# A change to a kernel

A Trainium2 kernel in raw Bass. Each change is traced through the code before it is run; then its result is given, and at the end why.

## The inputs

From the reference program:

~~~python
kernel_name = 'mk_recurrent_d1_jaxref_r8_bffde0'
_drawn_inputs = setup_inputs
def setup_inputs(seed: int=0):
    np.random.seed(seed)
    _w = jnp.asarray
    def _L0_attn_setup():
        import jax, jax.numpy as jnp
        import numpy as np
        from jax.scipy.special import logsumexp
        B, L, E = (2, 128, 128)
        H, D = (8, 64)
        N_ITERS = 20
        key = jax.random.key(seed)
        ks = jax.random.split(key, 5)
        s_in = 1.0 / np.sqrt(E)
        s_out = 1.0 / np.sqrt(H * D)
        return {'x': jax.random.normal(ks[0], (B, L, E), jnp.float32), 'Wq': jax.random.normal(ks[1], (E, H * D), jnp.float32) * s_in, 'bq': jnp.zeros((H * D,), jnp.float32), 'Wk': jax.random.normal(ks[2], (E, H * D), jnp.float32) * s_in, 'bk': jnp.zeros((H * D,), jnp.float32), 'Wv': jax.random.normal(ks[3], (E, H * D), jnp.float32) * s_in, 'bv': jnp.zeros((H * D,), jnp.float32), 'Wo': jax.random.normal(ks[4], (H * D, E), jnp.float32) * s_out, 'bo': jnp.zeros((E,), jnp.float32)}
    _L0_attn_in = _L0_attn_setup()
    def _L0_ffn_setup():
        import jax, jax.numpy as jnp
        import numpy as np
        B, N, D = (4, 256, 128)
        SPARSITY = 0.01
        key = jax.random.key(seed)
        k1, k2, k3 = jax.random.split(key, 3)
        x = jax.random.normal(k1, (B, N, D), dtype=jnp.float32)
        spatial = jax.random.normal(k2, (D, D), dtype=jnp.float32) * 0.02
        freq = jnp.fft.fft(spatial, axis=-1)
        k = int(D * SPARSITY)
        mag = jnp.abs(freq)
        kth = jax.lax.top_k(mag, k)[0][:, -1:]
        w_sparse = jnp.where(mag >= kth, freq, 0.0 + 0j)
        bias = jax.random.normal(k3, (D,), dtype=jnp.float32) * 0.01
        return {'x': x, 'w_freq_real': jnp.real(w_sparse).astype(jnp.float32), 'w_freq_imag': jnp.imag(w_sparse).astype(jnp.float32), 'bias': bias}
    _L0_ffn_in = _L0_ffn_setup()
    _d = {'L0_attn_x': _L0_attn_in['x'], 'L0_attn_Wq': _L0_attn_in['Wq'], 'L0_attn_bq': _L0_attn_in['bq'], 'L0_attn_Wk': _L0_attn_in['Wk'], 'L0_attn_bk': _L0_attn_in['bk'], 'L0_attn_Wv': _L0_attn_in['Wv'], 'L0_attn_bv': _L0_attn_in['bv'], 'L0_attn_Wo': _L0_attn_in['Wo'], 'L0_attn_bo': _L0_attn_in['bo'], 'L0_ffn_w_freq_real': _L0_ffn_in['w_freq_real'], 'L0_ffn_w_freq_imag': _L0_ffn_in['w_freq_imag'], 'L0_ffn_bias': _L0_ffn_in['bias']}
    _x0 = _d['L0_attn_x']
    _d['L0_attn_x'] = jax.random.normal(jax.random.fold_in(jax.random.key(seed), 1), (2, 1024, 128), dtype=_x0.dtype)
    del _x0
    return _d
def setup_inputs(seed=0):
    import zlib
    import numpy as np
    out = dict(_drawn_inputs(seed))
    spreads = {'L0_attn_bq': (0.0, 0.8),
     'L0_attn_bk': (0.0, 0.8),
     'L0_attn_bv': (0.0, 0.342),
     'L0_attn_bo': (0.0, 0.351)}
    factors = {'L0_ffn_bias': 8.0}
    for name, (base, spread) in spreads.items():
        noise = np.random.default_rng([zlib.crc32(name.encode()), seed]).standard_normal(out[name].shape)
        drawn = base * np.exp(spread * noise) if base else spread * noise
        out[name] = jnp.asarray(drawn.astype(out[name].dtype))
    for name, factor in factors.items():
        out[name] = (out[name] * factor).astype(out[name].dtype)
    return out
~~~

## The kernel

This version passes the check below. Parts that the changes do not touch are left out, as marked.

~~~python
from contextlib import ExitStack
import math
import concourse.bass as bass
from concourse import mybir
F32 = mybir.dt.float32
F16 = mybir.dt.float16
BF16 = mybir.dt.bfloat16
ACT = mybir.ActivationFunctionType
ALU = mybir.AluOpType
AX = mybir.AxisListType
P = 128
B, L, E = 2, 1024, 128
H, D = 8, 64
NT = L // P
NM = B * H
ITERS = 20
HALF = ITERS // 2
EPS = 1e-5
SCALE = 1.0 / math.sqrt(D)
SHIFT = 14 * math.log(2.0)
G = 4
GW = P // G
HALF_L = L // 2
A_ROW = D
def high_halves(ap):
    return ap.bitcast(BF16)[:, 1::2]
def prologue(nc, x, wq, bq, wk, bk, wv, bv, w_re, w_im, f_bias, dft_cos, dft_sin, q_hi, q_lo, k_hi, k_lo, v_dram, g_dram):
    T = B * NT
    with ExitStack() as ctx:
        def sb(name, shape, dt=F32):
            return ctx.enter_context(nc.sbuf_tensor(name, shape, dt))
        def sem(name):
            return ctx.enter_context(nc.semaphore(name))
        x_sb = sb("p_x", [P, T, E])
# ... lines 35 to 44 left out
        ident = sb("p_id", [P, P])
# ... lines 46 to 52 left out
        ps = [ctx.enter_context(nc.psum_tensor(f"p_ps{i}", [P, 512], F32)) for i in range(8)]
        x_in, w_in, c_in = sem("x_in"), sem("w_in"), sem("c_in")
        const_ready, ln_step, var_ready, std_ready = sem("const_ready"), sem("ln_step"), sem("var_ready"), sem("std_ready")
        tr_done, tr_copied = sem("tr_done"), sem("tr_copied")
        mm_done, hi_done, lo_done = sem("mm_done"), sem("hi_done"), sem("lo_done")
        f_done, f_copied = sem("f_done"), sem("f_copied")
        v_mm, v_done, y_mm, y_done, sig_done, g_done = (sem(n) for n in ("v_mm", "v_done", "y_mm", "y_done", "sig_done", "g_done"))
        written = sem("written")
        block = ctx.enter_context(nc.Block())
        QK = [(n, pair, c) for pair in range(H // 2) for n in "qk" for c in range(B * L // 512)]
        N_QK = len(QK)
        @block.sync
        def _(sp):
            sp.dma_start(x_sb[:, :, :], x.rearrange("b (t p) e -> p (b t) e", p=P)).then_inc(x_in, 16)
            for dst, src in ((dc, dft_cos), (ds_, dft_sin), (wr, w_re), (wi, w_im)):
                sp.dma_start(dst[:, :], src).then_inc(c_in, 16)
            for dst, src in ((wq_sb, wq), (wk_sb, wk), (wv_sb, wv)):
                sp.dma_start(dst[:, :], src).then_inc(w_in, 16)
            for dst, src in ((bq_sb, bq), (bk_sb, bk)):
                sp.dma_start(dst[:, :], src.rearrange("(c p) -> p c", p=P), allow_slow_non_contiguous=True).then_inc(w_in, 16)
            sp.dma_start(bv_sb[:, :], bv.rearrange("(a n) -> a n", a=1).partition_broadcast(P)).then_inc(w_in, 16)
            sp.dma_start(fb_sb[:, :], f_bias.rearrange("(a n) -> a n", a=1).partition_broadcast(P)).then_inc(w_in, 16)
            n_out = 0
            for i, (n, pair, c) in enumerate(QK):
                if c % 2 == 0:
                    continue
                b = c // 2
                sp.wait_ge(hi_done, i + 1)
                sp.wait_ge(lo_done, i + 1)
                m = b * H + 2 * pair
                for src, dst in ((hi[n], q_hi if n == "q" else k_hi), (lo[n], q_lo if n == "q" else k_lo)):
                    sp.dma_start(dst[m:m + 2].rearrange("m d t -> (m d) t"), src[:, pair, b * L:(b + 1) * L]).then_inc(written, 16)
                    n_out += 1
            for t in range(T):
                sp.wait_ge(v_done, t + 1)
                b, tb = t // NT, t % NT
                sp.dma_start(v_dram[b * H:(b + 1) * H, :, tb, :].rearrange("h p d -> p h d"),
                             v_sb[:, t, :].rearrange("p (h d) -> p h d", h=H)).then_inc(written, 16)
                n_out += 1
            sp.wait_ge(g_done, 1)
            sp.dma_start(g_dram, y[:, :, :]).then_inc(written, 16)
            sp.wait_ge(written, 16 * (n_out + 1))
        @block.gpsimd
        def _(pool):
            nc.gpsimd.memset(eps[:, :], EPS).then_inc(const_ready, 1)
            nc.gpsimd.memset(ident[:, :], 0.0).then_inc(const_ready, 1)
            pool.wait_ge(const_ready, 2)
            nc.gpsimd.affine_select(out=ident[:, :], in_=ident[:, :], compare_op=ALU.not_equal, fill=1.0,
                                    base=0, pattern=[[-1, P]], channel_multiplier=1).then_inc(const_ready, 1)
            pool.wait_ge(c_in, 64)
            nc.gpsimd.tensor_scalar(neg_ds[:, :], ds_[:, :], -1.0, None, ALU.mult).then_inc(const_ready, 1)
# ... lines 104 to 106 left out
            def step(ins):
                n[0] += 1
                ins.then_inc(ln_step, 1)
                dve.wait_ge(ln_step, n[0])
            def over(ap):
                return ap.unsqueeze(2).broadcast_to([P, T, E])
# ... lines 113 to 143 left out
        def _(act):
            act.wait_ge(var_ready, 1)
            act.wait_ge(const_ready, 1)
            nc.scalar.activation(var[:, :], var[:, :], ACT.Sqrt, bias=eps[:, 0:1], scale=1.0 / E).then_inc(std_ready, 1)
            act.wait_ge(w_in, 16 * 7)
            for i, (n, pair, c) in enumerate(QK):
                act.wait_ge(mm_done, i + 1)
                bias = (bq_sb if n == "q" else bk_sb)[:, pair:pair + 1]
                nc.scalar.activation(hi[n][:, pair, c * 512:(c + 1) * 512], ps[i % 4][:, :], ACT.Identity, bias=bias).then_inc(hi_done, 1)
            act.wait_ge(y_done, T // 4)
            nc.scalar.activation(sig[:, :, :], y[:, :, :], ACT.Sigmoid).then_inc(sig_done, 1)
        @block.tensor
        def _(pe):
            pe.wait_ge(const_ready, 3)
            pe.wait_ge(std_ready, 1)
            pe.wait_ge(ln_step, 6)
            for c in range(T // 4):
                for j in range(4):
                    last = nc.tensor.transpose(ps[c][:, j * P:(j + 1) * P], x_sb[:, 4 * c + j, :], ident[:, :])
                last.then_inc(tr_done, 1)
            pe.wait_ge(tr_copied, T // 4)
            pe.wait_ge(w_in, 16 * 7)
            for i, (n, pair, c) in enumerate(QK):
                if i >= 4:
                    pe.wait_ge(lo_done, i - 3)
                w = (wq_sb if n == "q" else wk_sb)[:, pair * P:(pair + 1) * P]
                nc.tensor.matmul(ps[i % 4][:, :], w, xT[:, c * 512:(c + 1) * 512], start=True, stop=True).then_inc(mm_done, 1)
            pe.wait_ge(c_in, 64)
            pe.wait_ge(const_ready, 4)
            nc.tensor.matmul(ps[4][:, 0:P], wr[:, :], dc[:, :], start=True, stop=False)
            nc.tensor.matmul(ps[4][:, 0:P], wi[:, :], ds_[:, :], start=False, stop=True).then_inc(f_done, 1)
            nc.tensor.matmul(ps[5][:, 0:P], wi[:, :], dc[:, :], start=True, stop=False)
            nc.tensor.matmul(ps[5][:, 0:P], wr[:, :], neg_ds[:, :], start=False, stop=True).then_inc(f_done, 1)
            pe.wait_ge(f_copied, 2)
            nc.tensor.matmul(ps[6][:, 0:P], ar[:, :], dc[:, :], start=True, stop=False)
            nc.tensor.matmul(ps[6][:, 0:P], ai[:, :], neg_ds[:, :], start=False, stop=True).then_inc(f_done, 1)
            for t in range(T):
                pe.wait_ge(lo_done, N_QK)
                if t >= 4:
                    pe.wait_ge(v_done, t - 3)
                nc.tensor.matmul(ps[t % 4][:, :], xT[:, t * P:(t + 1) * P], wv_sb[:, :], start=True, stop=True).then_inc(v_mm, 1)
            pe.wait_ge(f_copied, 3)
            for c in range(T // 4):
                if c >= 2:
                    pe.wait_ge(y_done, c - 1)
                for j in range(4):
                    t = 4 * c + j
                    last = nc.tensor.matmul(ps[4 + c % 2][:, j * P:(j + 1) * P], xT[:, t * P:(t + 1) * P], meff[:, :],
                                            start=True, stop=True)
                last.then_inc(y_mm, 1)
def sinkhorn(nc, q_hi, q_lo, k_hi, k_lo, v_dram, o_dram):
    with ExitStack() as ctx:
        def sb(name, shape, dt=F32):
            return ctx.enter_context(nc.sbuf_tensor(name, shape, dt))
        def sem(name):
            return ctx.enter_context(nc.semaphore(name))
        k_jp = [sb(f"k_jp{s}", [P, NT, 2, L], F16) for s in range(3)]
        k_ip = [sb(f"k_ip{s}", [P, 2, NT, L], F16) for s in range(3)]
# ... lines 202 to 207 left out
        ident = sb("ident", [P, P], F16)
        neg_max = sb("neg_max", [P, NT], F16)
        ps_mv = {r: ctx.enter_context(nc.psum_tensor(f"ps_{r}", [P, 512], F32)) for r in "XY"}
        ps_log = [ctx.enter_context(nc.psum_tensor(f"ps_log{i}", [P, 2, 512], F32)) for i in range(2)]
        ps_row = ctx.enter_context(nc.psum_tensor("ps_row", [P, 2, 512], F32))
        init, ident_zero = sem("init"), sem("ident_zero")
        qk_in, v_in, o_out = sem("qk_in"), sem("v_in"), sem("o_out")
# ... lines 215 to 223 left out
        w_step, w_copied, w_ready = sem("w_step"), sem("w_copied"), sem("w_ready")
        av_mm, av_sum = sem("av_mm"), sem("av_sum")
        o_ready = sem("o_ready")
        block = ctx.enter_context(nc.Block())
        def o_stage(s):
            return k_ip[s][:, 0, 0, :].bitcast(F32)
        def k_stage(s, buf):
            width = P // 2
            at = (NT - 2 + buf) * width
            return k_ip[s][:, :, :, :].rearrange("p h t n -> p (h t) n").bitcast(F32)[:, :, at:at + width]
        def vec3(s, side):
            return vec[s, side][:, :].rearrange("p (t c) -> p t c", c=3)
        def maxima(s, t):
            return vec3(slot(s + 1), "v")[:, t, 1]
        def vec_bf(s, side):
            return vec[s, side][:, :].bitcast(BF16).rearrange("p (t c two) -> p t c two", c=3, two=2)[:, :, :, 1]
        def slot(m_mod):
            return m_mod % 3
        def count(role, R, it, half):
            first = 2 * HALF * (R - 1) if role == "X" else 2 * HALF * R
            return first + 2 * it + half
        def role_slot(role, s):
            return slot(s + 2) if role == "X" else slot(s)
        def wait(eng, semaphore, value):
            if not isinstance(value, int) or value > 0:
                eng.wait_ge(semaphore, value)
        def rounds(eng, one_round):
            one_round(-1, 2, False, False, True, False)
            one_round(0, 0, False, True, True, False)
            one_round(1, 1, True, True, True, False)
            with eng.Fori(0, 4) as t:
                for c in range(3):
                    one_round(t * 3 + (2 + c), (2 + c) % 3, True, True, True, True)
            one_round(14, 14 % 3, True, True, True, True)
            one_round(15, 0, True, True, False, True)
            one_round(16, 1, True, False, False, True)
            one_round(17, 2, False, False, False, True)
        @block.tensor
        def _(pe):
            def product(role, R, s, it, half):
                n = count(role, R, it, half)
                ms = role_slot(role, s)
# ... lines 266 to 296 left out
            def column_logits(m, t, buf):
                pe.wait_ge(row_ready, m + 1)
                pe.wait_ge(lo_done, 2 + NT * m + t - 1)
                for f in range(2):
                    cols = slice(f * HALF_L, (f + 1) * HALF_L)
                    nc.tensor.matmul(ps_log[buf][:, f, :], k_main[:, bass.ts(t, P)], q_main[:, cols], start=True, stop=False)
                    last = nc.tensor.matmul(ps_log[buf][:, f, :], k_ext[0:A_ROW + 1, bass.ts(t, P)], q_ext[0:A_ROW + 1, cols],
                                            start=False, stop=True)
                last.then_inc(log_ready, 1)
            def shifts_as_row(m):
                pe.wait_ge(neg_ready, (NT + 1) * m + 1)
                for t in range(NT):
                    last = nc.tensor.matmul(ps_row[A_ROW:A_ROW + 1, t // 4, (t % 4) * P:(t % 4 + 1) * P], neg_max[:, t:t + 1],
                                            ident[:, :], start=True, stop=True)
                last.then_inc(row_ps, 1)
            def values(R, s, c):
                if c == 0:
# ... lines 314 to 317 left out
                for i in range(2):
                    for t in range(NT):
                        for h in range(2):
                            last = nc.tensor.matmul(ps_row[:, c % 2, i * 3 * D:(i + 1) * 3 * D],
                                                    k[:, t, h, (2 * c + i) * P:(2 * c + i + 1) * P],
                                                    vals_bf[:, :, t * D:(t + 1) * D],
                                                    start=(t == 0 and h == 0), stop=(t == NT - 1 and h == 1))
                last.then_inc(av_mm, 1)
            pe.wait_ge(init, INIT)
            def one_round(R, s, has_x, has_y, builds, finishes):
                m = R + 1
                def step(it, after=lambda slot_no: None):
                    for half in range(2):
                        if has_x:
                            product("X", R, s, it, half)
                        after(2 * half)
                        if has_y:
                            product("Y", R, s, it, half)
                        after(2 * half + 1)
                def between(it, n):
                    at = 4 * it + n
                    if finishes and at in VALUES_AT:
                        values(R, s, VALUES_AT.index(at))
                    if builds and at in ROWS_AT:
                        for t in (0, 1):
                            row_logits(m, 2 * ROWS_AT.index(at) + t, t)
                    if builds and at == SHIFT_AT:
                        shifts_as_row(m)
                for it in range(BUILD_IT):
                    step(it, lambda n: between(it, n))
                if builds:
                    with pe.Fori(0, NT // 2) as i:
                        for j in range(2):
                            step(i * 2 + (BUILD_IT + j), lambda n: column_logits(m, i * 2 + j, j) if n == 0 else None)
                elif has_x or has_y:
                    with pe.Fori(BUILD_IT, HALF) as it:
                        step(it)
            rounds(pe, one_round)
        @block.vector
        def _(dve):
            for r in "XY":
                nc.vector.memset(ps_mv[r][:, :], 0.0).then_inc(rows_done, 1)
            nc.vector.memset(k_ext[A_ROW:A_ROW + 1, :], 1.0).then_inc(lo_done, 2)
            def split(s, side, semaphore, n):
                v, bf = vec3(s, side), vec_bf(s, side)
                nc.vector.tensor_tensor(v[:, :, 1], v[:, :, 0], bf[:, :, 0], ALU.subtract).then_inc(semaphore, 1)
                dve.wait_ge(semaphore, n + 1)
                return nc.vector.tensor_tensor(v[:, :, 2], v[:, :, 1], bf[:, :, 1], ALU.subtract)
            def factor(role, R, s, it, half):
                n = count(role, R, it, half)
                side = "u" if half == 0 else "v"
# ... lines 369 to 376 left out
                dve.wait_ge(chain[role], done + 1)
                nc.vector.tensor_copy(tiles[low, 0, :, 3:6], tiles[high, 1, :, 0:3]).then_inc(chain[role], 1)
                nc.vector.tensor_copy(tiles[high, 0, :, 3:6], tiles[low, 1, :, 0:3]).then_inc(chain[role], 1)
                dve.wait_ge(chain[role], done + 3)
                nc.vector.reduce_sum(v[:, :, 1], tiles[:, 0, :, 0:6], axis=AX.X).then_inc(chain[role], 1)
                dve.wait_ge(chain[role], done + 4)
                nc.vector.reciprocal(v[:, :, 0], v[:, :, 1]).then_inc(chain[role], 1)
                dve.wait_ge(chain[role], done + 5)
                split(ms, side, chain[role], done + 5).then_inc(vec_ready[role], 1)
            def row_max(m, s, t, buf):
                dve.wait_ge(log_ready, 2 * NT * m + t + 1)
                nc.vector.reduce_max(maxima(s, bass.ds(t, 1)), ps_log[buf][:, :, :], axis=AX.XY).then_inc(rows_done, 1)
            def negate_rows(m, s):
                dve.wait_ge(rows_done, 2 + NT * m + NT)
                nc.vector.tensor_scalar(neg_max[:, :], maxima(s, slice(None)), -1.0, None, ALU.mult).then_inc(neg_ready, 1)
            def column_max(m, s, t, buf):
                col = bass.ts(t, 1)
                dve.wait_ge(log_ready, 2 * NT * m + NT + t + 1)
                nc.vector.reduce_max(maxima(s, col), ps_log[buf][:, :, :], axis=AX.XY).then_inc(max_step, 1)
                dve.wait_ge(max_step, NT * m + t + 1)
                nc.vector.tensor_scalar(neg_max[:, col], maxima(s, col), -1.0, None, ALU.mult).then_inc(neg_ready, 1)
                dve.wait_ge(neg_ready, (NT + 1) * m + t + 2)
                nc.vector.tensor_scalar(maxima(s, col), neg_max[:, col], SCALE, SHIFT, ALU.mult, ALU.add).then_inc(bias_ready, 1)
            def sum_values(R, s, c):
                o = o_stage(slot(s + 1)).rearrange("p (t d) -> p t d", d=D)
                dve.wait_ge(av_mm, 4 * (R - 2) + c + 1)
                nc.vector.reduce_sum(o[:, 2 * c:2 * c + 2, :],
                                     ps_row[:, c % 2, 0:6 * D].rearrange("p (i c d) -> p i d c", i=2, c=3),
                                     axis=AX.X).then_inc(av_sum, 1)
            def one_round(R, s, has_x, has_y, builds, finishes):
                m = R + 1
                def step(it, after=lambda slot_no: None):
                    for half in range(2):
                        if has_x:
                            factor("X", R, s, it, half)
                        after(2 * half)
                        if has_y:
                            factor("Y", R, s, it, half)
                        after(2 * half + 1)
                def between(it, n):
                    at = 4 * it + n
                    if finishes and at in VALUES_AT:
                        sum_values(R, s, VALUES_AT.index(at))
                    if builds and at in ROWS_AT:
                        for t in (0, 1):
                            row_max(m, s, 2 * ROWS_AT.index(at) + t, t)
                        if at == ROWS_AT[-1]:
                            negate_rows(m, s)
                    if finishes and at == SHIFT_AT:
                        dve.wait_ge(o_ready, R - 1)
                for it in range(BUILD_IT):
                    step(it, lambda n: between(it, n))
                if builds:
                    with dve.Fori(0, NT // 2) as i:
                        for j in range(2):
                            step(i * 2 + (BUILD_IT + j), lambda n: column_max(m, s, i * 2 + j, j) if n == 0 else None)
                    dve.wait_ge(v0_exp, m + 1)
                    split(slot(s + 1), "v", v0_step, m).then_inc(v0_ready, 1)
                elif has_x or has_y:
                    with dve.Fori(BUILD_IT, HALF) as it:
                        step(it)
            rounds(dve, one_round)
        @block.scalar
        def _(act):
            def exponentials(m, s, t, buf):
                k = k_jp[slot(s + 1)]
                logits = ps_log[buf][:, :, :].rearrange("p f n -> p (f n)")
                bias = maxima(s, bass.ds(t, 1))
                act.wait_ge(lo_done, 2 + NT * m + t - 1)
                act.wait_ge(bias_ready, NT * m + t + 1)
                nc.scalar.activation(k[:, bass.ds(t, 1), 0, :], logits.unsqueeze(1), ACT.Exp, bias=bias, scale=SCALE).then_inc(exp_done, 1)
                nc.scalar.activation(k_stage(slot(s + 1), buf), logits.rearrange("p (b n) -> p b n", b=2 * NT), ACT.Exp, bias=bias,
                                     scale=SCALE).then_inc(exp_done, 1)
            act.wait_ge(init, INIT)
            def one_round(R, s, has_x, has_y, builds, finishes):
                m = R + 1
                if finishes:
                    for c in range(2):
                        act.wait_ge(w_step, 2 * (R - 2) + c + 1)
                        nc.scalar.activation(vals_bf[:, c, :], vals[:, :], ACT.Copy).then_inc(w_copied, 1)
                if not builds:
                    return
                act.wait_ge(row_ps, m + 1)
                nc.scalar.activation(q_ext[A_ROW:A_ROW + 1, :], ps_row[A_ROW:A_ROW + 1, :, :].rearrange("p f n -> p (f n)"), ACT.Copy)\
                    .then_inc(row_ready, 1)
                wait(act, av_mm, 4 * (m - 2) if not isinstance(m, int) or m >= 3 else 0)
                wait(act, o_out, 16 * (m - 2) if not isinstance(m, int) or m >= 3 else 0)
                with act.Fori(0, NT // 2) as i:
                    for j in range(2):
                        exponentials(m, s, i * 2 + j, j)
                nc.scalar.activation(vec3(slot(s + 1), "v")[:, :, 0], neg_max[:, :], ACT.Exp, scale=-SCALE).then_inc(v0_exp, 1)
            rounds(act, one_round)
        @block.gpsimd
        def _(pool):
            nc.gpsimd.memset(ident[:, :], 0.0).then_inc(ident_zero, 1)
            pool.wait_ge(ident_zero, 1)
            nc.gpsimd.affine_select(out=ident[:, :], in_=ident[:, :], compare_op=ALU.not_equal, fill=1.0,
                                    base=0, pattern=[[-1, P]], channel_multiplier=1).then_inc(init, 1)
            def values_and_output(R, ms):
                pool.wait_ge(vec_ready["X"], 2 * HALF * (R - 1))
                pool.wait_ge(v_in, 16 * (R - 1))
                v = vec3(ms, "v")[:, :, 0].unsqueeze(2).broadcast_to([P, NT, D])
                first = vals[:, :].rearrange("p (t d) -> p t d", d=D)
                nc.gpsimd.tensor_tensor(first, first, v, ALU.mult).then_inc(w_step, 1)
                pool.wait_ge(w_copied, 2 * (R - 2) + 1)
                nc.gpsimd.tensor_tensor(vals[:, :], vals[:, :], vals_bf[:, 0, :], ALU.subtract).then_inc(w_step, 1)
                pool.wait_ge(w_copied, 2 * (R - 2) + 2)
                nc.gpsimd.tensor_tensor(vals_bf[:, 2, :], vals[:, :], vals_bf[:, 1, :], ALU.subtract).then_inc(w_ready, 1)
                o = o_stage(ms).rearrange("p (t d) -> p t d", d=D)
                u = vec3(ms, "u")[:, :, 0].unsqueeze(2).broadcast_to([P, NT, D])
                pool.wait_ge(av_sum, 4 * (R - 1))
                nc.gpsimd.tensor_tensor(o, o, u, ALU.mult).then_inc(o_ready, 1)
            def one_round(R, s, has_x, has_y, builds, finishes):
                if finishes:
                    values_and_output(R, slot(s + 1))
                if builds:
                    k = k_jp[slot(s + 1)]
                    with pool.Fori(0, NT // 2) as i:
                        for j in range(2):
                            t = i * 2 + j
                            pool.wait_ge(exp_done, 2 * NT * (R + 1) + 2 * t + 2)
                            pieces = "p o (b n) -> p (o b) n"
                            nc.gpsimd.tensor_tensor(k[:, bass.ds(t, 1), 1, :].rearrange(pieces, b=2 * NT), k_stage(slot(s + 1), j),
                                                    k[:, bass.ds(t, 1), 0, :].rearrange(pieces, b=2 * NT), ALU.subtract).then_inc(lo_done, 1)
            rounds(pool, one_round)
        @block.sync
        def _(sp):
            sp.wait_ge(init, INIT)
            def one_round(R, s, has_x, has_y, builds, finishes):
                m = R + 1
                if builds:
                    wait(sp, log_ready, 2 * NT * m)
                    for dst, src in ((q_main[0:D, :], q_hi), (q_main[D:P, :], q_lo), (q_ext[0:D, :], q_hi),
                                     (k_main[0:D, :], k_hi), (k_main[D:P, :], k_hi), (k_ext[0:D, :], k_lo)):
                        sp.dma_start(dst.unsqueeze(1), src[bass.ds(m, 1)].rearrange("m d t -> d m t")).then_inc(qk_in, 16)
                if finishes:
                    sp.wait_ge(av_mm, 4 * (R - 1))
                if has_x:
                    sp.dma_start(vals[:, :].unsqueeze(1),
                                 v_dram[bass.ds(R - 1, 1)].rearrange("m p t d -> p m (t d)")).then_inc(v_in, 16)
                if finishes:
                    sp.wait_ge(o_ready, R - 1)
                    o = o_stage(slot(s + 1))
                    sp.dma_start(o_dram[bass.ds(R - 2, 1)].rearrange("m p t d -> p m (t d)"), o.unsqueeze(1)).then_inc(o_out, 16)
                if builds:
                    if finishes:
                        sp.wait_ge(o_out, 16 * (R - 1))
                    for t in range(NT):
                        sp.wait_ge(lo_done, 2 + NT * m + t + 1)
                        sp.dma_start_transpose(k_ip[slot(s + 1)][:, :, :, t * P:(t + 1) * P].rearrange("p h t n -> p (h t) n"),
                                               k_jp[slot(s + 1)][:, t, :, :].rearrange("p h n -> p (h n)")).then_inc(turned, 16)
            for R in range(-1, NM + 2):
                one_round(R, R % 3, 1 <= R <= NM, 0 <= R < NM, R + 1 < NM, R >= 2)
            sp.wait_ge(o_out, 16 * NM)
CHAIN = 6
VALUES_AT = (1, 2, 3, 4)
ROWS_AT = (2, 3, 4, 5)
SHIFT_AT = 6
BUILD_IT = HALF - NT
INIT = 1
def epilogue(nc, x, wo, bo, o_dram, g_dram, out):
    T = B * NT
    with ExitStack() as ctx:
        def sb(name, shape, dt=F32):
            return ctx.enter_context(nc.sbuf_tensor(name, shape, dt))
        def sem(name):
            return ctx.enter_context(nc.semaphore(name))
        o_sb = sb("e_o", [P, B, NT, H * D])
        oT = sb("e_oT", [P, 2, 512])
        wo_sb = sb("e_wo", [P, H // 2, E])
        bo_sb = sb("e_bo", [P, E])
        x_sb, g_sb, y = sb("e_x", [P, T, E]), sb("e_g", [P, T, E]), sb("e_y", [P, T, E])
        ident = sb("e_id", [P, P])
        ps_t = [ctx.enter_context(nc.psum_tensor(f"e_pt{i}", [P, 512], F32)) for i in range(2)]
        ps_y = [ctx.enter_context(nc.psum_tensor(f"e_py{i}", [P, 512], F32)) for i in range(2)]
        o_in, w_in, xg_in, written = [sem("o_in0"), sem("o_in1")], sem("w_in"), sem("xg_in"), sem("written")
        id_step, tr_done, tr_copied, y_mm, y_done, y_step = (sem(n) for n in ("id_step", "tr_done", "tr_copied", "y_mm", "y_done", "y_step"))
        block = ctx.enter_context(nc.Block())
        out_v = out.rearrange("b (t p) e -> p (b t) e", p=P)
        @block.sync
        def _(sp):
            for b in range(B):
                for h in range(H):
                    sp.dma_start(o_sb[:, b, :, h * D:(h + 1) * D], o_dram[b * H + h]).then_inc(o_in[b], 16)
            sp.dma_start(wo_sb[:, :, :], wo.rearrange("(c p) e -> p c e", p=P)).then_inc(w_in, 16)
            sp.dma_start(bo_sb[:, :], bo.rearrange("(a n) -> a n", a=1).partition_broadcast(P)).then_inc(w_in, 16)
            sp.dma_start(x_sb[:, :, :], x.rearrange("b (t p) e -> p (b t) e", p=P)).then_inc(xg_in, 16)
            sp.dma_start(g_sb[:, :, :], g_dram).then_inc(xg_in, 16)
            for c in range(T // 4):
                sp.wait_ge(y_done, c + 1)
                sp.dma_start(out_v[:, 4 * c:4 * c + 4, :], y[:, 4 * c:4 * c + 4, :]).then_inc(written, 16)
            sp.wait_ge(written, 16 * (T // 4))
        @block.gpsimd
        def _(pool):
            nc.gpsimd.memset(ident[:, :], 0.0).then_inc(id_step, 1)
            pool.wait_ge(id_step, 1)
            nc.gpsimd.affine_select(out=ident[:, :], in_=ident[:, :], compare_op=ALU.not_equal, fill=1.0,
                                    base=0, pattern=[[-1, P]], channel_multiplier=1).then_inc(id_step, 1)
        @block.tensor
        def _(pe):
            pe.wait_ge(id_step, 2)
            pe.wait_ge(w_in, 32)
            def project(t):
                pe.wait_ge(tr_copied, t + 1)
                if t >= 8 and t % 4 == 0:
                    pe.wait_ge(y_done, t // 4 - 1)
                for pair in range(H // 2):
                    last = nc.tensor.matmul(ps_y[t // 4 % 2][:, (t % 4) * P:(t % 4 + 1) * P], oT[:, t % 2, pair * P:(pair + 1) * P],
                                            wo_sb[:, pair, :], start=(pair == 0), stop=(pair == H // 2 - 1))
                last.then_inc(y_mm, 1)
            for t in range(T):
                b, tb = t // NT, t % NT
                pe.wait_ge(o_in[b], 16 * H)
                if t >= 2:
                    pe.wait_ge(tr_copied, t - 1)
                for pair in range(H // 2):
                    last = nc.tensor.transpose(ps_t[t % 2][:, pair * P:(pair + 1) * P],
                                               o_sb[:, b, tb, pair * P:(pair + 1) * P], ident[:, :])
                last.then_inc(tr_done, 1)
                if t:
                    project(t - 1)
            project(T - 1)
        @block.scalar
        def _(act):
            for t in range(T):
                act.wait_ge(tr_done, t + 1)
                if t >= 2:
                    act.wait_ge(y_mm, t - 1)
                nc.scalar.activation(oT[:, t % 2, :], ps_t[t % 2][:, :], ACT.Copy).then_inc(tr_copied, 1)
        @block.vector
        def _(dve):
            n = 0
            dve.wait_ge(xg_in, 32)
            dve.wait_ge(w_in, 32)
            for c in range(T // 4):
                part = slice(4 * c, 4 * c + 4)
                dve.wait_ge(y_mm, 4 * c + 4)
                nc.vector.tensor_tensor(y[:, part, :], ps_y[c % 2][:, :].rearrange("p (t e) -> p t e", t=4),
                                        bo_sb[:, :].unsqueeze(1).broadcast_to([P, 4, E]), ALU.add).then_inc(y_step, 1)
                dve.wait_ge(y_step, 2 * c + 1)
                nc.vector.tensor_tensor(y[:, part, :], y[:, part, :], g_sb[:, part, :], ALU.mult).then_inc(y_step, 1)
                dve.wait_ge(y_step, 2 * c + 2)
                nc.vector.tensor_tensor(y[:, part, :], y[:, part, :], x_sb[:, part, :], ALU.add).then_inc(y_done, 1)
def build(nc, a, out):
    def scratch(name, shape, dt):
        return nc.dram_tensor(name, shape, dt, kind="Internal").ap()
    q_hi, q_lo, k_hi, k_lo = (scratch(n, [NM, D, L], F16) for n in ("q_hi", "q_lo", "k_hi", "k_lo"))
    v_dram = scratch("v_scratch", [NM, P, NT, D], F32)
    o_dram = scratch("o_scratch", [NM, P, NT, D], F32)
    g_dram = scratch("g_scratch", [P, B * NT, E], F32)
    prologue(nc, a["L0_attn_x"], a["L0_attn_Wq"], a["L0_attn_bq"], a["L0_attn_Wk"], a["L0_attn_bk"], a["L0_attn_Wv"], a["L0_attn_bv"],
             a["L0_ffn_w_freq_real"], a["L0_ffn_w_freq_imag"], a["L0_ffn_bias"], a["dft_cos"], a["dft_sin"],
             q_hi, q_lo, k_hi, k_lo, v_dram, g_dram)
    sinkhorn(nc, q_hi, q_lo, k_hi, k_lo, v_dram, o_dram)
    epilogue(nc, a["L0_attn_x"], a["L0_attn_Wo"], a["L0_attn_bo"], o_dram, g_dram, out)
_INS = ["L0_attn_x", "L0_attn_Wq", "L0_attn_bq", "L0_attn_Wk", "L0_attn_bk", "L0_attn_Wv", "L0_attn_bv", "L0_attn_Wo", "L0_attn_bo",
        "L0_ffn_w_freq_real", "L0_ffn_w_freq_imag", "L0_ffn_bias"]
def kernel(**inputs):
# ... lines 635 to 643 left out
    aps = {name: nc.dram_tensor(f"in_{name}", a.shape, _mybir.dt.from_np(a.dtype), kind="ExternalInput").ap() for name, a in arrays.items()}
    out = nc.dram_tensor("out_0", (B, L, E), _mybir.dt.float32, kind="ExternalOutput").ap()
# ... lines 646 to 649 left out
~~~

## The check

Each version is built for the chip and then run in the instruction-level simulator with its race detector on. The run must end, and the outputs must be finite and agree with the reference within bounds. A version can fail by a data race, a semaphore race, a deadlock, NaN or inf, wrong values, a read of memory that it has not written, or a refusal by the build. The simulator fills memory that was never written with NaN and refuses most reads of bytes that still belong to an earlier tile.

## Change 1, to the kernel above

~~~diff
--- before.py
+++ after.py
@@ -191,7 +191,7 @@
                     last = nc.tensor.matmul(ps[4 + c % 2][:, j * P:(j + 1) * P], xT[:, t * P:(t + 1) * P], meff[:, :],
                                             start=True, stop=True)
                 last.then_inc(y_mm, 1)
-def sinkhorn(nc, q_hi, q_lo, k_hi, k_lo, v_dram, o_dram):
+def sinkhorn(nc, q_hi, q_lo, k_hi, k_lo, v_dram, o_dram, x, wo, bo, g_dram, out):
     with ExitStack() as ctx:
         def sb(name, shape, dt=F32):
             return ctx.enter_context(nc.sbuf_tensor(name, shape, dt))
@@ -224,6 +224,10 @@
         w_step, w_copied, w_ready = sem("w_step"), sem("w_copied"), sem("w_ready")
         av_mm, av_sum = sem("av_mm"), sem("av_sum")
         o_ready = sem("o_ready")
+        e_in, e_ident = sem("e_in"), sem("e_ident")
+        e_turned, e_copied = sem("e_turned"), sem("e_copied")
+        e_mm, e_read = sem("e_mm"), sem("e_read")
+        e_step, e_out, e_written = sem("e_step"), sem("e_out"), sem("e_written")
         block = ctx.enter_context(nc.Block())
         def o_stage(s):
             return k_ip[s][:, 0, 0, :].bitcast(F32)
@@ -231,6 +235,22 @@
             width = P // 2
             at = (NT - 2 + buf) * width
             return k_ip[s][:, :, :, :].rearrange("p h t n -> p (h t) n").bitcast(F32)[:, :, at:at + width]
+        e_o = k_jp[1][:, :, :, :].rearrange("p t h n -> p (t h n)").bitcast(F32).rearrange("p (t n) -> p t n", t=B * NT)
+        spare = k_ip[1][:, :, :, :].rearrange("p h t n -> p (h t n)").bitcast(F32)
+        e_x, e_g, e_y = (spare[:, i * B * L:(i + 1) * B * L].rearrange("p (t e) -> p t e", e=E) for i in range(3))
+        spare = spare[:, 3 * B * L:]
+        e_wo, e_bo = spare[:, 0:H // 2 * E].rearrange("p (c e) -> p c e", e=E), spare[:, H // 2 * E:H // 2 * E + E]
+        e_oT = spare[:, H // 2 * E + E:H // 2 * E + E + 2 * 512].rearrange("p (b n) -> p b n", b=2)
+        e_id = spare[:, H // 2 * E + E + 2 * 512:H // 2 * E + E + 2 * 512 + P]
+        UNITS = [[(t, c) for c in range(4)] for t in range(NT)] + [[(t, c) for c in range(3)] for t in range(NT, 2 * NT)] + \
+                [[(t + i, 3) for i in range(4)] for t in (NT, NT + 4)]
+        GROUP = [u // 4 for u in range(2 * NT)] + [4, 5]
+        EARLY = 2 * NT
+        def o_view(R):
+            if isinstance(R, int) and R - 2 >= STORED:
+                h = R - 2 - H
+                return e_o[:, NT:2 * NT, h * D:(h + 1) * D]
+            return None
         def vec3(s, side):
             return vec[s, side][:, :].rearrange("p (t c) -> p t c", c=3)
         def maxima(s, t):
@@ -323,6 +343,27 @@
                                                     vals_bf[:, :, t * D:(t + 1) * D],
                                                     start=(t == 0 and h == 0), stop=(t == NT - 1 and h == 1))
                 last.then_inc(av_mm, 1)
+            def turn_heads(u):
+                if u == 0:
+                    pe.wait_ge(e_in, 16 * (STORED + 4))
+                    pe.wait_ge(e_ident, 2)
+                if u == EARLY:
+                    pe.wait_ge(o_ready, NM)
+                if u >= 2:
+                    pe.wait_ge(e_copied, u - 1)
+                for i, (t, c) in enumerate(UNITS[u]):
+                    last = nc.tensor.transpose(ps_log[0][:, u % 2, i * P:(i + 1) * P], e_o[:, t, c * P:(c + 1) * P], e_id)
+                last.then_inc(e_turned, 1)
+            def heads_times_wo(u):
+                c_out = GROUP[u]
+                pe.wait_ge(e_copied, u + 1)
+                if c_out >= 2:
+                    pe.wait_ge(e_read, c_out - 1)
+                for i, (t, c) in enumerate(UNITS[u]):
+                    alone = u >= EARLY
+                    last = nc.tensor.matmul(ps_log[1][:, c_out % 2, (t % 4) * P:(t % 4 + 1) * P], e_oT[:, u % 2, i * P:(i + 1) * P],
+                                            e_wo[:, c, :], start=(alone or i == 0), stop=(alone or i == len(UNITS[u]) - 1))
+                last.then_inc(e_mm, 1)
             pe.wait_ge(init, INIT)
             def one_round(R, s, has_x, has_y, builds, finishes):
                 m = R + 1
@@ -349,10 +390,24 @@
                     with pe.Fori(0, NT // 2) as i:
                         for j in range(2):
                             step(i * 2 + (BUILD_IT + j), lambda n: column_logits(m, i * 2 + j, j) if n == 0 else None)
-                elif has_x or has_y:
+                elif has_y:
                     with pe.Fori(BUILD_IT, HALF) as it:
                         step(it)
+                elif has_x:
+                    def output_unit(it, n):
+                        if n % 2 == 0:
+                            u = 2 * (it - BUILD_IT) + n // 2
+                            turn_heads(u)
+                            if u:
+                                heads_times_wo(u - 1)
+                    for it in range(BUILD_IT, HALF):
+                        step(it, lambda n: output_unit(it, n))
+                    heads_times_wo(EARLY - 1)
             rounds(pe, one_round)
+            for u in (EARLY, EARLY + 1):
+                turn_heads(u)
+            for u in (EARLY, EARLY + 1):
+                heads_times_wo(u)
         @block.vector
         def _(dve):
             for r in "XY":
@@ -403,6 +458,20 @@
                 nc.vector.reduce_sum(o[:, 2 * c:2 * c + 2, :],
                                      ps_row[:, c % 2, 0:6 * D].rearrange("p (i c d) -> p i d c", i=2, c=3),
                                      axis=AX.X).then_inc(av_sum, 1)
+            e_steps = [0]
+            def output_group(c):
+                tiles = slice(4 * (c if c < 4 else c - 2), 4 * (c if c < 4 else c - 2) + 4)
+                y = e_y[:, tiles, :]
+                dve.wait_ge(e_mm, 4 * (c + 1) if c < 4 else EARLY + c - 3)
+                more = e_bo.unsqueeze(1).broadcast_to([P, 4, E]) if c < 4 else y
+                nc.vector.tensor_tensor(y, ps_log[1][:, c % 2, :].rearrange("p (t e) -> p t e", t=4), more, ALU.add).then_inc(e_read, 1)
+                if c in (2, 3):
+                    return
+                dve.wait_ge(e_read, c + 1)
+                e_steps[0] += 1
+                nc.vector.tensor_tensor(y, y, e_g[:, tiles, :], ALU.mult).then_inc(e_step, 1)
+                dve.wait_ge(e_step, e_steps[0])
+                nc.vector.tensor_tensor(y, y, e_x[:, tiles, :], ALU.add).then_inc(e_out, 1)
             def one_round(R, s, has_x, has_y, builds, finishes):
                 m = R + 1
                 def step(it, after=lambda slot_no: None):
@@ -432,10 +501,16 @@
                             step(i * 2 + (BUILD_IT + j), lambda n: column_max(m, s, i * 2 + j, j) if n == 0 else None)
                     dve.wait_ge(v0_exp, m + 1)
                     split(slot(s + 1), "v", v0_step, m).then_inc(v0_ready, 1)
-                elif has_x or has_y:
+                elif has_y:
                     with dve.Fori(BUILD_IT, HALF) as it:
                         step(it)
+                elif has_x:
+                    for it in range(BUILD_IT, HALF):
+                        step(it, lambda n: output_group(it - BUILD_IT - 2) if n == 0 and it > BUILD_IT and it % 2 == 0 else None)
+                    output_group(3)
             rounds(dve, one_round)
+            output_group(4)
+            output_group(5)
         @block.scalar
         def _(act):
             def exponentials(m, s, t, buf):
@@ -447,6 +522,12 @@
                 nc.scalar.activation(k[:, bass.ds(t, 1), 0, :], logits.unsqueeze(1), ACT.Exp, bias=bias, scale=SCALE).then_inc(exp_done, 1)
                 nc.scalar.activation(k_stage(slot(s + 1), buf), logits.rearrange("p (b n) -> p b n", b=2 * NT), ACT.Exp, bias=bias,
                                      scale=SCALE).then_inc(exp_done, 1)
+            def copy_unit(u):
+                act.wait_ge(e_turned, u + 1)
+                if u >= 2:
+                    act.wait_ge(e_mm, u - 1)
+                width = len(UNITS[u]) * P
+                nc.scalar.activation(e_oT[:, u % 2, 0:width], ps_log[0][:, u % 2, 0:width], ACT.Copy).then_inc(e_copied, 1)
             act.wait_ge(init, INIT)
             def one_round(R, s, has_x, has_y, builds, finishes):
                 m = R + 1
@@ -455,6 +536,9 @@
                         act.wait_ge(w_step, 2 * (R - 2) + c + 1)
                         nc.scalar.activation(vals_bf[:, c, :], vals[:, :], ACT.Copy).then_inc(w_copied, 1)
                 if not builds:
+                    if has_x and not has_y:
+                        for u in range(EARLY):
+                            copy_unit(u)
                     return
                 act.wait_ge(row_ps, m + 1)
                 nc.scalar.activation(q_ext[A_ROW:A_ROW + 1, :], ps_row[A_ROW:A_ROW + 1, :, :].rearrange("p f n -> p (f n)"), ACT.Copy)\
@@ -466,6 +550,8 @@
                         exponentials(m, s, i * 2 + j, j)
                 nc.scalar.activation(vec3(slot(s + 1), "v")[:, :, 0], neg_max[:, :], ACT.Exp, scale=-SCALE).then_inc(v0_exp, 1)
             rounds(act, one_round)
+            copy_unit(EARLY)
+            copy_unit(EARLY + 1)
         @block.gpsimd
         def _(pool):
             nc.gpsimd.memset(ident[:, :], 0.0).then_inc(ident_zero, 1)
@@ -485,8 +571,16 @@
                 o = o_stage(ms).rearrange("p (t d) -> p t d", d=D)
                 u = vec3(ms, "u")[:, :, 0].unsqueeze(2).broadcast_to([P, NT, D])
                 pool.wait_ge(av_sum, 4 * (R - 1))
-                nc.gpsimd.tensor_tensor(o, o, u, ALU.mult).then_inc(o_ready, 1)
+                kept = o_view(R)
+                nc.gpsimd.tensor_tensor(o if kept is None else kept, o, u, ALU.mult).then_inc(o_ready, 1)
             def one_round(R, s, has_x, has_y, builds, finishes):
+                if isinstance(R, int) and R == NM:
+                    pool.wait_ge(av_mm, 4 * STORED)
+                    pool.wait_ge(o_out, 16 * STORED)
+                    nc.gpsimd.memset(e_id, 0.0).then_inc(e_ident, 1)
+                    pool.wait_ge(e_ident, 1)
+                    nc.gpsimd.affine_select(out=e_id, in_=e_id, compare_op=ALU.not_equal, fill=1.0,
+                                            base=0, pattern=[[-1, P]], channel_multiplier=1).then_inc(e_ident, 1)
                 if finishes:
                     values_and_output(R, slot(s + 1))
                 if builds:
@@ -514,7 +608,16 @@
                 if has_x:
                     sp.dma_start(vals[:, :].unsqueeze(1),
                                  v_dram[bass.ds(R - 1, 1)].rearrange("m p t d -> p m (t d)")).then_inc(v_in, 16)
-                if finishes:
+                if R == NM:
+                    sp.wait_ge(o_out, 16 * STORED)
+                    for i in range(STORED):
+                        b, h = i // H, i % H
+                        sp.dma_start(e_o[:, b * NT:(b + 1) * NT, h * D:(h + 1) * D], o_dram[i]).then_inc(e_in, 16)
+                    sp.dma_start(e_wo, wo.rearrange("(c p) e -> p c e", p=P)).then_inc(e_in, 16)
+                    sp.dma_start(e_bo, bo.rearrange("(a n) -> a n", a=1).partition_broadcast(P)).then_inc(e_in, 16)
+                    sp.dma_start(e_x, x.rearrange("b (t p) e -> p (b t) e", p=P)).then_inc(e_in, 16)
+                    sp.dma_start(e_g, g_dram).then_inc(e_in, 16)
+                if finishes and R - 2 < STORED:
                     sp.wait_ge(o_ready, R - 1)
                     o = o_stage(slot(s + 1))
                     sp.dma_start(o_dram[bass.ds(R - 2, 1)].rearrange("m p t d -> p m (t d)"), o.unsqueeze(1)).then_inc(o_out, 16)
@@ -527,108 +630,29 @@
                                                k_jp[slot(s + 1)][:, t, :, :].rearrange("p h n -> p (h n)")).then_inc(turned, 16)
             for R in range(-1, NM + 2):
                 one_round(R, R % 3, 1 <= R <= NM, 0 <= R < NM, R + 1 < NM, R >= 2)
-            sp.wait_ge(o_out, 16 * NM)
+            out_tiles = out.rearrange("b (t p) e -> p (b t) e", p=P)
+            for c in range(4):
+                sp.wait_ge(e_out, c + 1)
+                sp.dma_start(out_tiles[:, 4 * c:4 * c + 4, :], e_y[:, 4 * c:4 * c + 4, :]).then_inc(e_written, 16)
+            sp.wait_ge(e_written, 16 * 4)
 CHAIN = 6
 VALUES_AT = (1, 2, 3, 4)
 ROWS_AT = (2, 3, 4, 5)
 SHIFT_AT = 6
 BUILD_IT = HALF - NT
+STORED = NM - 2
 INIT = 1
-def epilogue(nc, x, wo, bo, o_dram, g_dram, out):
-    T = B * NT
-    with ExitStack() as ctx:
-        def sb(name, shape, dt=F32):
-            return ctx.enter_context(nc.sbuf_tensor(name, shape, dt))
-        def sem(name):
-            return ctx.enter_context(nc.semaphore(name))
-        o_sb = sb("e_o", [P, B, NT, H * D])
-        oT = sb("e_oT", [P, 2, 512])
-        wo_sb = sb("e_wo", [P, H // 2, E])
-        bo_sb = sb("e_bo", [P, E])
-        x_sb, g_sb, y = sb("e_x", [P, T, E]), sb("e_g", [P, T, E]), sb("e_y", [P, T, E])
-        ident = sb("e_id", [P, P])
-        ps_t = [ctx.enter_context(nc.psum_tensor(f"e_pt{i}", [P, 512], F32)) for i in range(2)]
-        ps_y = [ctx.enter_context(nc.psum_tensor(f"e_py{i}", [P, 512], F32)) for i in range(2)]
-        o_in, w_in, xg_in, written = [sem("o_in0"), sem("o_in1")], sem("w_in"), sem("xg_in"), sem("written")
-        id_step, tr_done, tr_copied, y_mm, y_done, y_step = (sem(n) for n in ("id_step", "tr_done", "tr_copied", "y_mm", "y_done", "y_step"))
-        block = ctx.enter_context(nc.Block())
-        out_v = out.rearrange("b (t p) e -> p (b t) e", p=P)
-        @block.sync
-        def _(sp):
-            for b in range(B):
-                for h in range(H):
-                    sp.dma_start(o_sb[:, b, :, h * D:(h + 1) * D], o_dram[b * H + h]).then_inc(o_in[b], 16)
-            sp.dma_start(wo_sb[:, :, :], wo.rearrange("(c p) e -> p c e", p=P)).then_inc(w_in, 16)
-            sp.dma_start(bo_sb[:, :], bo.rearrange("(a n) -> a n", a=1).partition_broadcast(P)).then_inc(w_in, 16)
-            sp.dma_start(x_sb[:, :, :], x.rearrange("b (t p) e -> p (b t) e", p=P)).then_inc(xg_in, 16)
-            sp.dma_start(g_sb[:, :, :], g_dram).then_inc(xg_in, 16)
-            for c in range(T // 4):
-                sp.wait_ge(y_done, c + 1)
-                sp.dma_start(out_v[:, 4 * c:4 * c + 4, :], y[:, 4 * c:4 * c + 4, :]).then_inc(written, 16)
-            sp.wait_ge(written, 16 * (T // 4))
-        @block.gpsimd
-        def _(pool):
-            nc.gpsimd.memset(ident[:, :], 0.0).then_inc(id_step, 1)
-            pool.wait_ge(id_step, 1)
-            nc.gpsimd.affine_select(out=ident[:, :], in_=ident[:, :], compare_op=ALU.not_equal, fill=1.0,
-                                    base=0, pattern=[[-1, P]], channel_multiplier=1).then_inc(id_step, 1)
-        @block.tensor
-        def _(pe):
-            pe.wait_ge(id_step, 2)
-            pe.wait_ge(w_in, 32)
-            def project(t):
-                pe.wait_ge(tr_copied, t + 1)
-                if t >= 8 and t % 4 == 0:
-                    pe.wait_ge(y_done, t // 4 - 1)
-                for pair in range(H // 2):
-                    last = nc.tensor.matmul(ps_y[t // 4 % 2][:, (t % 4) * P:(t % 4 + 1) * P], oT[:, t % 2, pair * P:(pair + 1) * P],
-                                            wo_sb[:, pair, :], start=(pair == 0), stop=(pair == H // 2 - 1))
-                last.then_inc(y_mm, 1)
-            for t in range(T):
-                b, tb = t // NT, t % NT
-                pe.wait_ge(o_in[b], 16 * H)
-                if t >= 2:
-                    pe.wait_ge(tr_copied, t - 1)
-                for pair in range(H // 2):
-                    last = nc.tensor.transpose(ps_t[t % 2][:, pair * P:(pair + 1) * P],
-                                               o_sb[:, b, tb, pair * P:(pair + 1) * P], ident[:, :])
-                last.then_inc(tr_done, 1)
-                if t:
-                    project(t - 1)
-            project(T - 1)
-        @block.scalar
-        def _(act):
-            for t in range(T):
-                act.wait_ge(tr_done, t + 1)
-                if t >= 2:
-                    act.wait_ge(y_mm, t - 1)
-                nc.scalar.activation(oT[:, t % 2, :], ps_t[t % 2][:, :], ACT.Copy).then_inc(tr_copied, 1)
-        @block.vector
-        def _(dve):
-            n = 0
-            dve.wait_ge(xg_in, 32)
-            dve.wait_ge(w_in, 32)
-            for c in range(T // 4):
-                part = slice(4 * c, 4 * c + 4)
-                dve.wait_ge(y_mm, 4 * c + 4)
-                nc.vector.tensor_tensor(y[:, part, :], ps_y[c % 2][:, :].rearrange("p (t e) -> p t e", t=4),
-                                        bo_sb[:, :].unsqueeze(1).broadcast_to([P, 4, E]), ALU.add).then_inc(y_step, 1)
-                dve.wait_ge(y_step, 2 * c + 1)
-                nc.vector.tensor_tensor(y[:, part, :], y[:, part, :], g_sb[:, part, :], ALU.mult).then_inc(y_step, 1)
-                dve.wait_ge(y_step, 2 * c + 2)
-                nc.vector.tensor_tensor(y[:, part, :], y[:, part, :], x_sb[:, part, :], ALU.add).then_inc(y_done, 1)
 def build(nc, a, out):
     def scratch(name, shape, dt):
         return nc.dram_tensor(name, shape, dt, kind="Internal").ap()
     q_hi, q_lo, k_hi, k_lo = (scratch(n, [NM, D, L], F16) for n in ("q_hi", "q_lo", "k_hi", "k_lo"))
     v_dram = scratch("v_scratch", [NM, P, NT, D], F32)
-    o_dram = scratch("o_scratch", [NM, P, NT, D], F32)
+    o_dram = scratch("o_scratch", [STORED, P, NT, D], F32)
     g_dram = scratch("g_scratch", [P, B * NT, E], F32)
     prologue(nc, a["L0_attn_x"], a["L0_attn_Wq"], a["L0_attn_bq"], a["L0_attn_Wk"], a["L0_attn_bk"], a["L0_attn_Wv"], a["L0_attn_bv"],
              a["L0_ffn_w_freq_real"], a["L0_ffn_w_freq_imag"], a["L0_ffn_bias"], a["dft_cos"], a["dft_sin"],
              q_hi, q_lo, k_hi, k_lo, v_dram, g_dram)
-    sinkhorn(nc, q_hi, q_lo, k_hi, k_lo, v_dram, o_dram)
-    epilogue(nc, a["L0_attn_x"], a["L0_attn_Wo"], a["L0_attn_bo"], o_dram, g_dram, out)
+    sinkhorn(nc, q_hi, q_lo, k_hi, k_lo, v_dram, o_dram, a["L0_attn_x"], a["L0_attn_Wo"], a["L0_attn_bo"], g_dram, out)
 _INS = ["L0_attn_x", "L0_attn_Wq", "L0_attn_bq", "L0_attn_Wk", "L0_attn_bk", "L0_attn_Wv", "L0_attn_bv", "L0_attn_Wo", "L0_attn_bo",
         "L0_ffn_w_freq_real", "L0_ffn_w_freq_imag", "L0_ffn_bias"]
 def kernel(**inputs):
~~~

### Trace

1. The hunks, in the diff's order.
- `sinkhorn` takes x, wo, bo, g_dram and out, and gains semaphores e_in, e_ident, e_turned, e_copied, e_mm, e_read, e_step, e_out and e_written.
- Views: `e_o` over `k_jp[1]`; `e_x, e_g, e_y, e_wo, e_bo, e_oT, e_id` over `k_ip[1]`; lists UNITS and GROUP, EARLY = 16, and `o_view`.
- PE: `turn_heads` into `ps_log[0]`, `heads_times_wo` into `ps_log[1]`, interleaved in round 16, with units 16 and 17 after all rounds.
- DVE: `output_group(c)` called in round 16, then groups 4 and 5 at the end.
- ACT: `copy_unit` for 16 units in round 16, then two more.
- Pool: identity at R = 16; heads 14 and 15 go to `e_o` instead of `o_stage`.
- SP: 18 loads at R = 16, output stores at the end. STORED = 14, a smaller `o_dram`, and the epilogue removed.

2. Sizes. `k_jp[1]` holds 8*2*1024 = 16384 F16, which is 8192 F32 or 16 tiles of 512 = H*D. `k_ip[1]` also gives 8192 F32. The three views x, g and y take 3*2048 = 6144. The rest is 512 + 128 + 1024 + 128 = 1792 of 2048. Everything fits.

3. Is slot 1 free when round 16 fills it? Head 13 has slot 1 and finishes in round 15. SP at R = 16 waits `av_mm` 4*15 = 60 and `o_out` 16*14 = 224 before its loads. Pool waits `av_mm` 56 and `o_out` 224 before `e_id`. Head 13's values products and its store from `o_stage(1)` are then complete. Round 16 itself uses slot 2 for finishing and slot 0 for X. Closed by those waits.

4. Does SP's wait for `av_mm` 60 block PE? The values of head 14 come at `at` 1 to 4, in iterations 0 and 1. `turn_heads(0)`, which waits `e_in` 16*18, first comes at it = 2. The loads number 14 + 4 = 18, so the count agrees and the order is sound.

5. Are heads 14 and 15 placed correctly? `o_view(16)` gives h = 14 - 8 = 6 and `o_view(17)` gives 7: tiles 8 to 15, columns 384 to 511. SP writes b = 1 only for h = 0..5, so the bytes are disjoint. Units 8 to 15 take c = 0..2 (columns 0 to 383), and units 16 and 17 take c = 3 after `pe.wait_ge(o_ready, NM)`. Closed.

6. Are the PSUM banks of `ps_log` free? The last builds are in round 14. ACT's exponentials there precede Pool's `lo_done`, which SP awaits before its transposes and thus before the loads behind `e_in`. DVE's column maxima precede `bias_ready`, which ACT awaits. Ordered. In `ps_log[1]`, each tile's accumulation finishes before the next tile's `start`, so the clearing of a whole bank's bits that the Trainium skill's PSUM page describes costs nothing.

7. The unit handshakes. `turn_heads(u)` waits `e_copied` u-1, the copy of unit u-2 from the same bank. `copy_unit(u)` waits `e_mm` u-1, the product of unit u-2 from the same `e_oT` half. `heads_times_wo(u)` waits `e_copied` u+1, and from group 2 on `e_read` c_out-1. These agree, provided that DVE runs groups 0, 1, 2, 3 in order.

8. Does DVE run them in that order? The call is `output_group(it - BUILD_IT - 2) if n == 0 and it > BUILD_IT and it % 2 == 0`. With BUILD_IT = 2 the range is 2 to 9.
- it = 2 fails `it > BUILD_IT`.
- it = 4 gives group 0.
- it = 6 gives group 2, not 1.
- it = 8 gives group 4, not 2.

Then `output_group(3)`, and after the rounds 4 and 5. Group 1 is never run, and group 4 is called twice.

9. Group 0 at it = 4 waits `e_mm` 4. PE at it = 4, n = 0 has u = 4 and issues `turn_heads(4)` and `heads_times_wo(3)`, the fourth increment, after the same half's product. This is met, and `e_read` becomes 1.

10. Group 2 at it = 6, n = 0 waits `e_mm` 4*(2+1) = 12, the product of unit 11. PE issues `heads_times_wo(11)` when u = 12, at it = 8, n = 0. DVE stands after `factor("X", ..., 6, 0)`. PE can go on to it = 6, n = 2, u = 9 and issue `heads_times_wo(8)`, so `e_mm` is 9. That product's group is 2 and its `e_read` 1 is met. To go further, PE's product at it = 7 would need the factor of it = 6, half 1, which DVE has queued behind the wait. `product`, `factor`, `values`, `row_logits` and `kernel` are partly left out, so the exact wait in `product` is not visible. The alternation of vectors suggests the stop here, but does the hang depend on that unseen line?

11. Test it on printed lines only. Suppose that PE ran ahead and group 2 passed. At it = 8, DVE calls group 4, whose wait is `EARLY + c - 3` = 17 on `e_mm`. The 17th increment is that of unit 16, `heads_times_wo(16)`, which PE issues after all rounds and after `turn_heads(16)` with `pe.wait_ge(o_ready, NM)`.
The sixteenth `o_ready` comes from Pool in R = 17 after `pool.wait_ge(av_sum, 64)`. The last four `av_sum` increments come from DVE's `sum_values` in round 17, later in DVE's own program than this group 4. DVE waits for PE, PE for Pool, Pool for DVE. No line breaks that cycle.

12. Could another failure come first? Up to it = 6 the new accesses are group 0, units 0 to 9, the loads, Pool's identity in `e_id` and its write of head 14 to `e_o`. Group 0 reads bank 0 of `ps_log[1]` while units 4 to 7 write bank 1. Unit 8 returns to bank 0 only after `e_read` 1. DVE's reads of `e_bo`, `e_g` and `e_x` follow `e_mm`, which follows PE's `e_in` wait. No race is visible before the stop. The skipped group 1 would also leave tiles 4 to 7 unwritten, but that store is never reached.

13. Forecast: the layout and the handshakes hold, but the group index steps by 2. DVE should stop in round 16 on `e_mm`, at 12 for group 2, and on the printed lines no later than at 17 for group 4, which waits on DVE's own later work. This is certain on every schedule, so a deadlock is expected.

Verdict before the run: it deadlocks (chance of passing: 3 in 100).

### Result

The version deadlocked.

~~~text
DeadlockException: Deadlock detected!
simulate(): machine quiescent with 52 timeline(s) still parked — deadlock:
  core 0 I-10504: parked on SemWait { wait: SyncWait { sync_type: semaphore, id: 153, ant_name: Some("e_turned"), wait_mode: sem_ge_imm, wait_value: Some(11), wait_reg: None }, receive_overhead_ns: 4 }
  core 0 I-11004: parked on SemWait { wait: SyncWait { sync_type: semaphore, id: 130, ant_name: Some("vec_ready_X"), wait_mode: sem_ge_imm, wait_value: Some(320), wait_reg: None }, receive_overhead_ns: 8 }
  core 0 I-11474: parked on SemWait { wait: SyncWait { sync_type: semaphore, id: 148, ant_name: Some("av_mm"), wait_mode: sem_ge_imm, wait_value: Some(64), wait_reg: None }, receive_overhead_ns: 0 }
  core 0 I-6174: parked on SemWait { wait: SyncWait { sync_type: semaphore, id: 130, ant_name: Some("vec_ready_X"), wait_mode: sem_ge_imm, wait_value: Some(314), wait_reg: None }, receive_overhead_ns: 29 }
~~~

## Trying a fix

Step 8 found the skipped group 1; step 10's stop is confirmed. PE's vec_ready_X 314 is the X product of it = 7, half 0; ACT's e_turned 11 is unit 10. Pool's 320 and SP's av_mm 64 belong to round 17. DVE's line is not among the four printed.

~~~diff
--- before.py
+++ after.py
@@ -507,5 +507,5 @@
                 elif has_x:
                     for it in range(BUILD_IT, HALF):
-                        step(it, lambda n: output_group(it - BUILD_IT - 2) if n == 0 and it > BUILD_IT and it % 2 == 0 else None)
+                        step(it, lambda n: output_group((it - BUILD_IT) // 2 - 1) if n == 0 and it > BUILD_IT and it % 2 == 0 else None)
                     output_group(3)
             rounds(dve, one_round)
~~~

Iterations 4, 6 and 8 now run groups 0, 1 and 2, waiting for e_mm 4, 8 and 12, which PE supplies at units 4, 8 and 12 in the same slots. Group 3 follows with 16. The e_read, e_step and e_out counts then agree through groups 4 and 5. The main risk is a hidden fault in the final stage, which the first run never reached; its printed waits and tile order agree. Chance of passing: 92 in 100.

The patched version passed the check.

The passing run bears out the cause: with groups 0, 1, 2 and 3 run in order, round 16 ends and the final stage and its values hold (the patched version was not run on a chip). The patch cures the fault by correcting the index. It adds no wait and gives up no overlap. Calling groups 0 to 2 only after the loop would not serve. At it = 6 PE waits for `e_read` 1, from group 0, in `heads_times_wo(8)`, and its product of it = 7 stands behind that wait. DVE's factor of it = 7, inside the loop, needs that product (the wait in `factor` is among the left-out lines), so DVE would never reach group 0.

## Why change 1 failed

The deciding rule follows from the code: an in-order stream cannot pass a wait whose increments depend on its own later work. Before the change the epilogue was a separate block, in which DVE ran `for c in range(T // 4)`: every group once, in order, with no factor queued behind it. A chip would hang too (not run); the Trainium skill's page on debugging hangs names unsatisfiable waits as a usual cause.

The trace in hindsight. Steps 8 and 10 decided it, and both hold. Step 10 asked whether the hang depends on the unseen wait in `product`; the run's parked PE wait answers that PE does stop at it = 7, half 0, for the factor that DVE has queued. Step 11's stop at 17 was a sound fallback from printed lines, not reached in the run. The second consequence in step 12, tiles 4 to 7 left unwritten, is gone in the patched version, which runs group 1 at it = 6.

To carry over. When consumer calls are interleaved in a filtered loop on one engine, list the index each admitted trip yields and compare each wait value with the increments the producer can have issued before it needs that consumer's next work.
